# A change to a kernel

A Trainium2 kernel in Tile for eight cores. Each change is traced through the code before it is run; then its result is given, and at the end why.

## The inputs

From the reference program:

~~~python
kernel_name = 'mk_decoder_postln_d1_seqx_r4_422b66'
~~~

The reference program's inputs, by name, type and shape, before any split over the cores:

~~~text
x: bfloat16 [16, 128, 1024]
ctx_4096: bfloat16 [16, 128, 1024]
L0_attn_W_in: bfloat16 [4096, 1024]
L0_attn_conv_w: bfloat16 [2048, 4]
L0_attn_conv_b: bfloat16 [2048]
L0_attn_W_x: bfloat16 [96, 2048]
L0_attn_W_dt: bfloat16 [2048, 64]
L0_attn_b_dt: bfloat16 [2048]
L0_attn_A_log: bfloat16 [2048, 16]
L0_attn_D: bfloat16 [2048]
L0_attn_W_out: bfloat16 [1024, 2048]
L0_xattn_Wq: bfloat16 [512, 128]
L0_xattn_Wk: bfloat16 [512, 128]
L0_xattn_Wv: bfloat16 [512, 128]
L0_xattn_Wo: bfloat16 [128, 512]
L0_xattn_bo: bfloat16 [128]
L0_xattn_g: bfloat16 [1, 128, 1]
L0_ffn_router_w: bfloat16 [4, 1024]
L0_ffn_A: bfloat16 [4, 16, 1024]
L0_ffn_B: bfloat16 [4, 1024, 16]
~~~

## The kernel

This version passes the check below. Parts that the changes do not touch are left out, as marked.

~~~python
import contextlib
import math
import concourse.bass as bass
import concourse.tile as tile
from concourse import mybir
from concourse.masks import make_identity
from concourse.kernels.custom_comms.mesh import tile_mesh_allgather_device
BF = mybir.dt.bfloat16
F32 = mybir.dt.float32
ACT = mybir.ActivationFunctionType
ALU = mybir.AluOpType
AX = mybir.AxisListType
P = 128
H = 1024
DIN = 2048
KT = 16
N = 16
R = 64
NB = 2
HB = 8
def input_shard_spec():
    r = ("core_a", "core_b", "hbm")
    return {"x": (r, None, None), "ctx_4096": (r, None, None)}
def kernel(tc, ins, outs):
# ... lines 25 to 29 left out
    ):
        def st(shape, dt, name, tag=None, bufs=1):
            return cp.tile(shape, dt, name=name, tag=tag or name, bufs=bufs)
        def ps(tag, name, dt=F32, bufs=2):
            w = 512 if dt == F32 else 1024
            return pp.tile([P, w], dt, name=name, tag=tag, bufs=bufs)
        TAGS = {"pb": 2, "y": 1, "f": 1, "wo": 4}
# ... lines 37 to 40 left out
        def rps(which, name, dt=F32):
            lst, k = rot[which]
            rot[which][1] += 1
            t = lst[k % len(lst)]
            return ps(t, name, dt, TAGS[t])
        E = mybir.EngineType
# ... lines 47 to 50 left out
        WqT = st([P, 1, 512], BF, "WqT")
        WoT = st([P, 4, P], BF, "WoT")
        ctxTt = st([P, NB, HB, P], BF, "ctxTt")
        ctxT = [ctxTt[:, b] for b in range(NB)]
        wxT = st([P, KT, 96], BF, "wxT")
        ctx = st([P, NB, H], BF, "ctx")
        wv = st([P, 4, P], BF, "wv")
        smallw = st([16, 6 * P], BF, "smallw")
        alog = st([16, P, N], BF, "alog", "dB")
        wdt = st([P, KT, R], BF, "wdt")
        wdtT = st([R + 1, DIN], BF, "wdtT")
# ... lines 62 to 95 left out
        ident = st([P, P], BF, "ident")
# ... lines 97 to 109 left out
        hsel = st([P, 4, 8], BF, "hsel")
# ... lines 111 to 114 left out
        hselT = st([8, 512], BF, "hselT")
        nhselT = st([8, 512], BF, "nhselT")
# ... lines 117 to 120 left out
        NA = 2
# ... lines 122 to 127 left out
        kq = [(b, k, hf) for b in range(NB) for k in range(4) for hf in range(2)]
        def kmax():
            if kq:
                b, k, hf = kq.pop(0)
                pk = rps("pro", "kps")
                pe.matmul(pk[:], WkT[:, 0, k * P:(k + 1) * P], ctx[:, b, hf * 512:(hf + 1) * 512], start=True, stop=True)
                dve.tensor_reduce(mx2[:, b, k, hf:hf + 1], pk[:], AX.X, ALU.max)
        for _ in range(3):
            kmax()
        cvec = st([P, 6, KT], F32, "cvec")
        pt = rps("pro", "cvps", BF)
        for j in range(4):
            pe.transpose(pt[:, j * KT:(j + 1) * KT], smallw[:, 0:512].rearrange("k (p j) -> k j p", j=4)[:, j, :], ident[0:16, 0:16])
        for j in range(2):
            pe.transpose(pt[:, (4 + j) * KT:(5 + j) * KT], smallw[:, 512 + j * P:512 + (j + 1) * P], ident[0:16, 0:16])
        dve.tensor_copy(cvec[:].rearrange("p a b -> p (a b)"), pt[:, 0:6 * KT])
        for _ in range(3):
            kmax()
        nA = st([P, KT, N], F32, "nA")
        pt = rps("pro", "alps", BF)
        for n in range(N):
            pe.transpose(pt[:, n * KT:(n + 1) * KT], alog[:, :, n], ident[0:16, 0:16])
        act.activation(nA[:].rearrange("p k n -> p n k"), pt[:, 0:N * KT].rearrange("p (n k) -> p n k", n=N), ACT.Exp)
        act.preload_act_table_set("silu_and_others")
        for _ in range(2):
            kmax()
        u = st([P, KT, NB, P], BF, "u")
        cvd_t = st([P, 2, 2, 4, P], BF, "cvd_t", "gh")
        acc_t = st([P, 2, 2, NB, P], F32, "acc_t", "Cb")
        pssm = ps("y", "pssm", F32, 1)
        Dd = st([P, KT, P], BF, "Dd")
        convd = {}
        for s_ in range(1, 8, 2):
            if s_ == 5:
                pool.tensor_scalar(nA[:], nA[:], -1.0, None, ALU.mult)
            convd[s_] = cvd_t[:, (s_ // 2) % 2]
        def build_convd(s_):
            for j in range(2):
                for jj in range(4):
                    pool.tensor_scalar(convd[s_][:, j, jj, :], ident[:], cvec[:, jj, 2 * s_ + j:2 * s_ + j + 1], None, ALU.mult)
        build_convd(1)
        build_convd(3)
        def ssm_mm(kt):
            for b in range(NB):
                pe.matmul(pssm[:, b * 96:(b + 1) * 96], u[:, kt, b, :], wxT[:, kt, :], start=(kt == 0 and b == 0), stop=(kt == KT - 1), skip_group_check=True)
        def in_proj(s_):
            pi = rps("pro", "inps")
            for j in range(2):
                kt = 2 * s_ + j
                for hb in range(HB):
                    pe.matmul(pi[:, j * 256:(j + 1) * 256], win[kt // 4][:, hb, (kt % 4) * P:(kt % 4 + 1) * P], xT[:, hb, :], start=(hb == 0), stop=(hb == HB - 1))
            act.activation(xpads[s_ % 3][:, :, :, 3:], pi[:].rearrange("p (k b t) -> p k b t", k=2, b=NB), ACT.Copy)
        def conv(s_):
            xpad = xpads[s_ % 3]
            if s_ % 2:
                pc = rps("pro", "cvps2")
                for j in range(2):
                    for jj in range(4):
                        pe.matmul(pc[:, j * 256:(j + 1) * 256], convd[s_][:, j, jj, :], xpad[:, j, :, jj:jj + P], start=(jj == 0), stop=(jj == 3))
                srcs = [pc[:, j * 256:(j + 1) * 256].rearrange("p (b t) -> p b t", b=NB) for j in range(2)]
                if s_ + 4 < 8:
                    build_convd(s_ + 4)
            else:
                acc = acc_t[:, (s_ // 2) % 2]
                for j in range(2):
                    kt = 2 * s_ + j
                    dve.tensor_scalar(acc[:, j], xpad[:, j, :, 0:P], cvec[:, 0, kt:kt + 1], None, ALU.mult)
                    for jj in range(1, 4):
                        dve.scalar_tensor_tensor(acc[:, j], xpad[:, j, :, jj:jj + P], cvec[:, jj, kt:kt + 1], acc[:, j], ALU.mult, ALU.add)
                srcs = [acc[:, j] for j in range(2)]
            for j in range(2):
                kt = 2 * s_ + j
                act.activation(u[:, kt, :, :], srcs[j], ACT.Silu, bias=cvec[:, 4, kt:kt + 1])
        def wdt_tr(g4):
            pt = rps("pro", "wdtps", BF)
            for j in range(8):
                pe.transpose(pt[0:R, j * P:(j + 1) * P], wdt[:, g4 * 8 + j, :], ident[:])
            dve.tensor_copy(wdtT[0:R, g4 * 1024:(g4 + 1) * 1024], pt[0:R, :])
        for s_ in range(8):
            in_proj(s_)
            if s_ >= 1:
                conv(s_ - 1)
            kmax()
            if s_ >= 3:
                ssm_mm(2 * s_ - 6)
                ssm_mm(2 * s_ - 5)
        ssm_mm(10)
        ssm_mm(11)
        conv(7)
        act.preload_act_table_set("softplus")
        wdt_tr(0)
        ssm_mm(12)
        ssm_mm(13)
        wdt_tr(1)
        ssm_mm(14)
        ssm_mm(15)
        for kt in range(KT):
            pool.tensor_scalar(Dd[:, kt, :], ident[:], cvec[:, 5, kt:kt + 1], None, ALU.mult)
        ssm = st([P, NB, 96], F32, "ssm")
        dve.tensor_copy(ssm[:].rearrange("p b c -> p (b c)"), pssm[:, 0:192])
        sq = st([P, NB, 96], F32, "sq")
        dve.tensor_tensor(sq[:], ssm[:], ssm[:], ALU.mult)
        ssq = st([P, 3, NB], F32, "ssq")
        rms = st([P, 3, NB], F32, "rms")
        dve.tensor_reduce(ssq[:, 0, :], sq[:, :, 0:R], AX.X, ALU.add)
        dve.tensor_scalar(ssq[:, 0, :], ssq[:, 0, :], 1.0 / R, 1e-6, ALU.mult, ALU.add)
        pool.tensor_tensor(rms[:, 0, :], ssq[:, 0, :], c_mh[:, 0:2], ALU.pow)
        dve.tensor_reduce(ssq[:, 1:3, :].rearrange("p a b -> p b a"), sq[:, :, R:96].rearrange("p b (a n) -> p b a n", a=2), AX.X, ALU.add)
        dve.tensor_scalar(ssq[:, 1:3, :], ssq[:, 1:3, :], 1.0 / N, 1e-6, ALU.mult, ALU.add)
        pool.tensor_tensor(rms[:, 1:3, :].rearrange("p a b -> p (a b)"), ssq[:, 1:3, :].rearrange("p a b -> p (a b)"), c_mh[:, 0:4], ALU.pow)
        tsn = st([P, NB, R], BF, "tsn")
        Bf = st([P, NB, N], F32, "Bf")
        Cf = st([P, NB, N], BF, "Cf")
        for b in range(NB):
            dve.tensor_scalar(tsn[:, b, :], ssm[:, b, 0:R], rms[:, 0, b:b + 1], None, ALU.mult)
        pt = rps("pro", "tsps", BF)
        for b in range(NB):
            pe.transpose(pt[0:R, b * P:(b + 1) * P], tsn[:, b, :], ident[:])
        dve.tensor_copy(tsT[0:R, :, :].rearrange("p b t -> p (b t)"), pt[0:R, 0:256])
        for b in range(NB):
            dve.tensor_scalar(Cf[:, b, :], ssm[:, b, R + N:96], rms[:, 2, b:b + 1], None, ALU.mult)
        for b in range(NB):
            dve.tensor_scalar(Bf[:, b, :], ssm[:, b, R:R + N], rms[:, 1, b:b + 1], None, ALU.mult)
# ... lines 251 to 253 left out
        Cb = st([P, NB, N, P], BF, "Cb")
        dB = st([P, NB, N, P], BF, "dB")
        CT = st([32, P], BF, "CT")
        def dt_part(k2):
            pd = rps("pro", "dtps")
            for j in range(2):
                kt = 2 * k2 + j
                pe.matmul(pd[:, j * 256:(j + 1) * 256], wdtT[:, kt * P:(kt + 1) * P], tsT[:].rearrange("p b t -> p (b t)"), start=True, stop=True)
            act.activation(dt[:, 2 * k2:2 * k2 + 2, :, :].rearrange("p k b t -> p (k b t)"), pd[:], ACT.Softplus)
        def dtu_mul(k2, eng):
            eng.tensor_tensor(dtu[k2][:], dt[:, 2 * k2:2 * k2 + 2, :, :], u[:, 2 * k2:2 * k2 + 2, :, :], ALU.mult)
        def dtu_tr(k2, eng, which="fill"):
            pt = rps(which, "dtuTps", BF)
            for b in range(NB):
                for j in range(2):
                    pe.transpose(pt[:, (b * 2 + j) * P:(b * 2 + j + 1) * P], dtu[k2][:, j, b, :], ident[:])
            dtuT[k2] = st([P, NB, 256], BF, f"dtuT{k2}", "dtuT", 3)
            o, i = dtuT[k2][:], pt[:, 0:512].rearrange("p (b d) -> p b d", b=2)
            if eng is act:
                act.activation(o, i, ACT.Copy)
            else:
                eng.tensor_copy(o, i)
        def build_dB(b, q):
            for n in range(4 * q, 4 * q + 4):
                dve.tensor_scalar(dB[:, b, n, :], ident[:], Bf[:, b, n:n + 1], None, ALU.mult)
        def build_Cb(b, q, eng):
            pc = rps("fill", "cbps")
            for n in range(4):
                pe.matmul(pc[:, n * P:(n + 1) * P], onehot[:, b * N + 4 * q + n, :], CT[:], start=True, stop=True)
            o = Cb[:, b, 4 * q:4 * q + 4, :].rearrange("p n t -> p (n t)")
            if eng is act:
                act.activation(o, pc[:], ACT.Copy)
            else:
                eng.tensor_copy(o, pc[:])
        def do_a(kt, n):
            act.activation(a_buf[kt % NA][:, :, n, 1:P], dt[:, kt, :, 1:P], ACT.Exp, scale=nA[:, kt, n:n + 1])
        dt_part(0)
        pt = rps("pro", "CTps", BF)
        pe.transpose(pt[0:32, 0:P], Cf[:].rearrange("p b n -> p (b n)"), ident[:])
        build_dB(0, 0)
        dve.tensor_copy(CT[:], pt[0:32, 0:P])
        dtu_mul(0, dve)
        build_dB(0, 1)
        for k2 in range(1, 8):
            dt_part(k2)
            if k2 == 1:
                dtu_tr(0, dve)
            if k2 <= 3:
                dtu_mul(k2, pool)
        build_dB(1, 0)
        act.preload_act_table_set("exp_and_others")
        for n in range(4):
            do_a(0, n)
        build_Cb(0, 0, dve)
        build_Cb(0, 1, act)
        for n in range(4, 8):
            do_a(0, n)
        build_dB(1, 1)
        build_Cb(1, 0, dve)
        early = {
            0: [lambda: build_Cb(1, 1, act)],
            1: [lambda: build_dB(0, 2), lambda: build_Cb(0, 2, act)],
            2: [lambda: build_dB(0, 3), lambda: build_Cb(0, 3, act)],
            3: [lambda: build_dB(1, 2), lambda: build_Cb(1, 2, act), lambda: dtu_mul(4, dve)],
            4: [lambda: build_dB(1, 3), lambda: build_Cb(1, 3, act), lambda: dtu_mul(5, dve)],
            5: [lambda: dtu_mul(6, dve)],
            6: [lambda: dtu_mul(7, dve)],
        }
        gth = {}
        gh = st([P, KT, NB, P], BF, "gh")
        MT = [st([P, 4, P], BF, f"MT{b}") for b in range(NB)]
        W2 = st([P, 8, P], BF, "W2")
        rAT = st([P, HB, 68], BF, "rAT")
        BTt = st([P, H], BF, "BT", "wxT")
        BT = BTt[0:R, :]
# ... lines 329 to 338 left out
        for i in range(2):
            tr(out=woutT[i][:], in_=ins["L0_attn_W_out"][i * 512:(i + 1) * 512, :])
        def gate(k2):
            box = []
            def part(z):
                j, hh = z // 2, z % 2
                if z == 0:
                    box.append(rps("fill", "gtps"))
                pi = box[0]
                kt = 2 * k2 + j
                for hb in range(hh * 4, hh * 4 + 4):
                    pe.matmul(pi[:, j * 256:(j + 1) * 256], wing[kt // 4][:, hb, (kt % 4) * P:(kt % 4 + 1) * P], xT[:, hb, :], start=(hb == 0), stop=(hb == HB - 1))
                if z == 3:
                    act.activation(gh[:, 2 * k2:2 * k2 + 2, :, :].rearrange("p k b t -> p (k b t)"), pi[:], ACT.Copy, scale=0.5)
            return [lambda z=z: part(z) for z in range(4)]
        def gtanh(k2):
            gth[k2] = st([P, 512], BF, f"gth{k2}", "gth", 2)
            act.activation(gth[k2][:], gh[:, 2 * k2:2 * k2 + 2, :, :].rearrange("p k b t -> p (k b t)"), ACT.Tanh)
        def f_w2(o2_):
            pw = rps("fill", "w2ps")
            for k in range(4):
                pe.matmul(pw[:, k * P:(k + 1) * P], wv[o2_ * 64:o2_ * 64 + 64, k, :], WoT[o2_ * 64:o2_ * 64 + 64, k, :], start=True, stop=True)
            act.activation(W2[:].rearrange("p (k o) c -> p o k c", o=2)[:, o2_], pw[:].rearrange("p (k c) -> p k c", k=4), ACT.Copy)
        def f_misc():
            dve.tensor_scalar(gsc[:], gg[:], math.sqrt(128.0), None, ALU.mult)
            dve.tensor_tensor(bog[:], bo[:], gsc[:], ALU.mult)
            dve.tensor_copy(bof[:], bo[:])
            pt = rps("fill", "hselps", BF)
            for k in range(4):
                pe.transpose(pt[0:8, k * P:(k + 1) * P], hsel[:, k, :], ident[:])
            act.activation(hselT[:], pt[0:8, 0:512], ACT.Copy)
            act.activation(nhselT[:], pt[0:8, 0:512], ACT.Copy, scale=-1.0)
        def f_rA():
            pt = rps("fill", "rAps", BF)
            for hb in range(HB):
                pe.transpose(pt[:, hb * 68:(hb + 1) * 68], rA[0:68, hb * P:(hb + 1) * P], ident[0:68, 0:68])
            act.activation(rAT[:].rearrange("p a b -> p (a b)"), pt[:, 0:HB * 68], ACT.Copy)
        def f_BT():
            pt = rps("fill", "BTps", BF)
            for hb in range(HB):
                pe.transpose(pt[0:R, hb * P:(hb + 1) * P], Bn[:, hb, :, :].rearrange("p e r -> p (e r)"), ident[:])
            act.activation(BT, pt[0:R, :], ACT.Copy, scale=4.0)
        def ctx_items(b):
            mxb = st([P, 4], BF, f"mxb{b}")
            nmx = st([1, 512], BF, f"nmx{b}", "nmx", 1)
            kh = st([P, HB, 512], BF, f"kh{b}", "kh")
            G = st([P, 512], BF, f"G{b}", "G", 1)
            rks = st([P, 4], F32, f"rks{b}")
            def f0():
                dve.tensor_tensor(mxb[:], mx2[:, b, :, 0], mx2[:, b, :, 1], ALU.max)
                pt = rps("fill", "mxps", BF)
                for k in range(4):
                    pe.transpose(pt[0:1, k * P:(k + 1) * P], mxb[:, k:k + 1], ident[:])
                act.activation(nmx[:], pt[0:1, 0:512], ACT.Copy, scale=-1.0)
            def f1(t8):
                pk = rps("fill", "khps")
                pe.matmul(pk[:], ctx[:, b, t8 * P:(t8 + 1) * P], WkT[:, 0, :], start=True, stop=False)
                pe.matmul(pk[:], ones[0:1, :], nmx[:], start=False, stop=True)
                act.activation(kh[:, t8, :], pk[:], ACT.Exp)
            box = []
            def f2(hh):
                if hh == 0:
                    box.append(rps("fill", "gps"))
                for t8 in range(hh * 4, hh * 4 + 4):
                    pe.matmul(box[0][:], ctxT[b][:, t8, :], kh[:, t8, :], start=(t8 == 0), stop=(t8 == 7))
                if hh == 1:
                    act.activation(G[:], box[0][:], ACT.Copy)
            def f3():
                pks = rps("fill", "ksps")
                for k in range(4):
                    for t8 in range(8):
                        pe.matmul(pks[:, k:k + 1], kh[:, t8, k * P:(k + 1) * P], ones[:, 0:1], start=(t8 == 0), stop=(t8 == 7))
                dve.reciprocal(rks[:], pks[:, 0:4])
                dve.tensor_scalar(rks[:], rks[:], 64 ** -0.5, None, ALU.mult)
            def f4():
                pm = rps("fill", "mps")
                for h in range(8):
                    k, o = h // 2, (h % 2) * 64
                    pe.matmul(pm[o:o + 64, k * P:(k + 1) * P], G[:, h * 64:(h + 1) * 64], W2[:, h, :], start=True, stop=True)
                for k in range(4):
                    act.activation(MT[b][:, k, :], pm[:, k * P:(k + 1) * P], ACT.Copy, scale=rks[:, k:k + 1])
            return [f0] + [(lambda t8=t8: f1(t8)) for t8 in range(8)] + [lambda: f2(0), lambda: f2(1), f3, f4]
        ev = []
        for k2 in range(1, 8):
            ev.append((16 * k2 - 9 - (k2 > 4) * 4 * (k2 - 4), lambda k2=k2: dtu_tr(k2, act, "fill" if k2 < 5 else "f")))
        for k2 in range(8):
            for z, f in enumerate(gate(k2)):
                ev.append((3 + 7.5 * k2 + 1.8 * z, f))
            ev.append((16 * k2 + 10, lambda k2=k2: gtanh(k2)))
        misc = [lambda: f_w2(0), lambda: f_w2(1), f_misc] + ctx_items(0) + ctx_items(1) + [f_rA, f_BT]
        for i_, f in enumerate(misc):
            ev.append((7.5 + 1.8 * i_, f))
        ev.sort(key=lambda z: z[0])
        WO0 = 68
        yg = gh
        NU = KT * 8
        LAG = 5
        def unit(i):
            kt, w = i // 8, i % 8
            p, z = w // 2, w % 2
            hf, b = (p // 2, p % 2) if kt < KT - 1 else (p % 2, p // 2)
            return kt, hf, b, 2 * hf + z
        pbt, hct, wo = {}, {}, []
        ybank = ps("y", "ybank", F32, 1)
        xtok = st([P, NB, H], BF, "xtok", "ctx")
        def do_b(i):
            kt, hf, b, q = unit(i)
            pbt[i] = ps("pb", "pbps", F32, 2)
            pe.matmul(pbt[i][:], dtuT[kt // 2][:, b, (kt % 2) * P:(kt % 2 + 1) * P], dB[:, b, 4 * q:4 * q + 4, :], start=True, stop=True)
        hbox = []
        def do_scan(i):
            kt, hf, b, q = unit(i)
            if i % 2 == 0:
                hbox.append(st([P, 1024], BF, "h", "h", 3))
            h = hbox[-1]
            z = i % 2
# ... lines 455 to 464 left out
        def ycols(kt, b):
            return (kt % 2) * 256 + b * P
        def do_nsum(i):
            kt, hf, b, q = unit(i)
            if i % 8 == 0:
                c = ycols(kt, 0)
                pe.matmul(ybank[:, c:c + 256], Dd[:, kt, :], u[:, kt, :, :], start=True, stop=False, skip_group_check=True)
            hc = hct.pop(i)
            c = ycols(kt, b)
            for n in range(4):
                pe.matmul(ybank[:, c:c + P], ident[:], hc[:, n * P:(n + 1) * P], start=False, stop=(q == 3 and n == 3), skip_group_check=True)
        def do_gate(kt, b0, nb, eng):
            t2 = st([P, 256], BF, "t2", "t2", 2)
            c = ycols(kt, b0)
            g0 = (kt % 2) * 256 + b0 * P
            dve.scalar_tensor_tensor(t2[:, 0:nb * P], gth[kt // 2][:, g0:g0 + nb * P], 1.0, ybank[:, c:c + nb * P], ALU.add, ALU.mult)
            eng.tensor_tensor(yg[:, kt, b0:b0 + nb, :].rearrange("p b t -> p (b t)"), t2[:, 0:nb * P], gh[:, kt, b0:b0 + nb, :].rearrange("p b t -> p (b t)"), ALU.mult)
        def wo_start():
            for b in range(NB):
                for hf in range(2):
                    t = ps("wo", f"wops{b}{hf}", F32, 4)
                    pe.matmul(t[:], ident[:], xtok[:, b, hf * 512:(hf + 1) * 512], start=True, stop=False)
                    wo.append(t)
        def wo_mm(kt, z):
            b, hf = z // 2, z % 2
            pe.matmul(wo[z][:], yg[:, kt, b, :], woutT[hf][:, kt, :], start=False, stop=(kt == KT - 1))
        wk = 0
        do_b(0)
        for i in range(NU):
# ... lines 494 to 496 left out
            do_scan(i)
            for f in early.pop(i, []):
                f()
            if kt == 0 and w < 2:
                for n in range(8 + 4 * w, 12 + 4 * w):
                    do_a(0, n)
            if kt + 1 < KT:
                do_a(kt + 1, 2 * w)
                do_a(kt + 1, 2 * w + 1)
            if i - LAG >= 0:
                do_nsum(i - LAG)
            while ev and i >= ev[0][0]:
                ev.pop(0)[1]()
            if i == WO0 - 2:
                sp.dma_start(out=xtok[:], in_=x_in[:, :, :].rearrange("b t h -> t b h"))
            if w == LAG and kt >= 1:
                do_gate(kt - 1, 0, NB, pool)
            if i == WO0:
                wo_start()
            elif i > WO0:
                for _ in range(2 if i > NU - 8 else 1):
                    if wk // 4 <= (i - LAG - 2) // 8 - 1 and wk < 4 * (KT - 1):
                        wo_mm(wk // 4, wk % 4)
                        wk += 1
        while ev:
            ev.pop(0)[1]()
        act.preload_act_table_set("natural_log_exp_and_others")
        L_ = KT - 1
        for i in range(NU - LAG, NU - 4):
            do_nsum(i)
        do_gate(L_, 0, 1, dve)
        while wk < 4 * (KT - 1):
            wo_mm(wk // 4, wk % 4)
            wk += 1
        wo_mm(L_, 0)
        wo_mm(L_, 1)
        for i in range(NU - 4, NU):
            do_nsum(i)
        do_gate(L_, 1, 1, dve)
        wo_mm(L_, 2)
        wo_mm(L_, 3)
        HF = [slice(0, 512), slice(512, 1024)]
        x12 = st([P, 4, H], BF, "x12", "dB")
        x1 = [x12[:, b, :] for b in range(NB)]
        x2 = [x12[:, 2 + b, :] for b in range(NB)]
        et = st([P, 2, 4, 512], BF, "et", "Cb")
        et2 = st([P, 2, 4, 512], BF, "et2", "u")
        t8k = st([P, 4, H], BF, "t8k", "dt")
        o2t = st([P, 4, 2, 512], BF, "o2t", "kh")
        rst = st([P, 2, 512], BF, "rst", "W2")
        lst = st([P, 2, 512], F32, "lst", "ctxTt")
        rnt = st([P, 4, 512], F32, "rnt", "abuf0")
        mt2 = st([P, NB, H], BF, "mt2", "wdtT")
        def ln_stats(st6, src, hf):
            dve.bn_stats(st6[:, hf, :], src)
        def ln_scale(st6, b, tag):
            mv = st([P, 2], F32, f"mv{tag}{b}")
            dve.bn_aggr(mv[:], st6[:].rearrange("p a b -> p (a b)"))
            lv = st([P, 3], F32, f"lv{tag}{b}")
            act.activation(lv[:, 0:1], mv[:, 1:2], ACT.Ln, bias=c_eps[:, 0:1])
            act.activation(lv[:, 1:2], lv[:, 0:1], ACT.Exp, scale=-0.5)
            dve.tensor_scalar(lv[:, 2:3], mv[:, 0:1], lv[:, 1:2], -1.0, ALU.mult, ALU.mult)
            return mv, lv
        def ln_apply(lv, out_ap, src, eng, mv):
            if eng is act:
                act.activation(out_ap, src, ACT.Identity, bias=lv[:, 2:3], scale=lv[:, 1:2])
            else:
                dve.tensor_scalar(out_ap, src, mv[:, 0:1], lv[:, 1:2], ALU.subtract, ALU.mult)
        r2 = {}
        st6b = [st([P, 2, 6], F32, f"st6b{b}") for b in range(NB)]
        def ln1(b):
            st6 = st([P, 2, 6], F32, f"st6a{b}")
            for hf in range(2):
                ln_stats(st6, wo[b * 2 + hf][:], hf)
            mv, lv = ln_scale(st6, b, "a")
            yield
            for hf in range(2):
                ln_apply(lv, x1[b][:, HF[hf]], wo[b * 2 + hf][:], act if hf == 0 else dve, mv)
            yield
        def half(b, hf):
            sl = HF[hf]
            e = (et if b == 0 else et2)[:, hf]
            o2, sq2 = o2t[:, b * 2 + hf, 0, :], o2t[:, b * 2 + hf, 1, :]
            rn = rnt[:, b * 2 + hf, :]
            rs = rst[0:8, hf, :]
            ls = lst[0:8, hf, :]
            m = mt2[0:8, b, sl]
            nmax = st([P, 4, 8], BF, f"nmax{b}{hf}")
            for t4 in range(4):
                t8 = hf * 4 + t4
                pq = rps("any", "qps")
                pe.matmul(pq[:], x1[b][:, t8 * P:(t8 + 1) * P], WqT[:, 0, :], start=True, stop=True)
                dve.tensor_reduce(nmax[:, t4, :], pq[:].rearrange("p (h d) -> p h d", h=8), AX.X, ALU.max)
            yield
            pt = rps("any", "mxT", BF)
            for t4 in range(4):
                pe.transpose(pt[0:8, t4 * P:(t4 + 1) * P], nmax[:, t4, :], ident[:])
            act.activation(m, pt[0:8, 0:512], ACT.Copy)
            yield
            for k in range(4):
                pq = rps("any", "q2ps")
                pe.matmul(pq[:], WqT[:, 0, k * P:(k + 1) * P], x1[b][:, sl], start=True, stop=False)
                pe.matmul(pq[:], nhselT[:, k * P:(k + 1) * P], m, start=False, stop=True)
                act.activation(e[:, k, :], pq[:], ACT.Exp)
            yield
            psm = rps("any", "smps")
            for k in range(4):
                pe.matmul(psm[0:8, :], hsel[:, k, :], e[:, k, :], start=(k == 0), stop=(k == 3))
            act.activation(ls, psm[0:8, :], ACT.Ln)
            act.activation(rs, ls, ACT.Exp, scale=-1.0)
            yield
            for k in range(4):
                pr = rps("any", "rbps")
                pe.matmul(pr[:], hselT[:, k * P:(k + 1) * P], rs, start=True, stop=True)
                dve.tensor_tensor(e[:, k, :], pr[:], e[:, k, :], ALU.mult)
            yield
            po = rps("any", "o2ps")
            for k in range(4):
                pe.matmul(po[:], MT[b][:, k, :], e[:, k, :], start=(k == 0), stop=(k == 3))
            act.activation(sq2, po[:], ACT.Square, bias=bof[:])
            act.activation(o2, po[:], ACT.Identity, bias=bog[:], scale=gsc[:])
            yield
            pn = rps("any", "nps")
            pe.matmul(pn[:], ones[:], sq2, start=True, stop=True)
            act.activation(rn, pn[:], ACT.Ln)
            act.activation(rn, rn, ACT.Exp, scale=-0.5)
            dve.scalar_tensor_tensor(o2, rn, 1e12, o2, ALU.min, ALU.mult)
            yield
            pr = rps("any", "r2ps")
            pe.matmul(pr[:], ident[:], x1[b][:, sl], start=True, stop=False)
            pe.matmul(pr[:], ident[:], o2, start=False, stop=True)
            ln_stats(st6b[b], pr[:], hf)
            r2[b, hf] = pr
            yield
        def post(b):
            mv, lv = ln_scale(st6b[b], b, "b")
            yield
            for hf in range(2):
                ln_apply(lv, x2[b][:, HF[hf]], r2[b, hf][:], act if hf == 0 else dve, mv)
            pt = rps("any", "x2T", BF)
            for hb in range(HB):
                pe.transpose(pt[:, hb * P:(hb + 1) * P], x2[b][:, hb * P:(hb + 1) * P], ident[:])
            x2T = t8k[:, b, :].rearrange("p (a c) -> p a c", a=HB)
            act.activation(t8k[:, b, 0:512], pt[:, 0:512], ACT.Copy)
            dve.tensor_copy(t8k[:, b, 512:1024], pt[:, 512:1024])
            yield
            pl = rps("any", "lmps")
            for hb in range(HB):
                pe.matmul(pl[:, 0:68], x2T[:, hb, :], rAT[:, hb, :], start=(hb == 0), stop=(hb == HB - 1))
            lm = st([P, 68], F32, f"lm{b}")
            dve.tensor_copy(lm[:], pl[:, 0:68])
            lg = lm[:, 64:68]
            nm = st([P, 4], F32, f"nm{b}")
            dve.tensor_reduce(nm[:, 0:1], lg, AX.X, ALU.max, negate=True)
            ex = st([P, 4], F32, f"ex{b}")
            act.activation(ex[:], lg, ACT.Exp, bias=nm[:, 0:1])
            l_j = lg.unsqueeze(1).to_broadcast([P, 4, 4])
            l_e = lg.unsqueeze(2).to_broadcast([P, 4, 4])
            gt = st([P, 4, 4], F32, f"gt{b}")
            eq = st([P, 4, 4], F32, f"eq{b}")
            dve.tensor_tensor(eq[:], l_j, l_e, ALU.is_equal)
            dve.tensor_tensor(gt[:], l_j, l_e, ALU.is_gt)
            dve.tensor_tensor(eq[:], eq[:], trilt[:], ALU.mult)
            dve.tensor_tensor(gt[:], gt[:], eq[:], ALU.add)
            rk = st([P, 4], F32, f"rk{b}")
            dve.tensor_reduce(rk[:], gt[:], AX.X, ALU.add)
            gv = st([P, 4], F32, f"gv{b}")
            dve.scalar_tensor_tensor(gv[:], rk[:], 1.5, ex[:], ALU.is_lt, ALU.mult)
            yield
            dve.tensor_reduce(nm[:, 1:2], gv[:], AX.X, ALU.add)
            dve.reciprocal(nm[:, 2:3], nm[:, 1:2])
            gm = st([P, 4, 16], BF, f"gm{b}")
            dve.scalar_tensor_tensor(gm[:], lm[:, 0:64].rearrange("p (e r) -> p e r", e=4), nm[:, 2:3], gv[:].unsqueeze(2).to_broadcast([P, 4, 16]), ALU.mult, ALU.mult)
            yield
            pt = rps("any", "gmT", BF)
            pe.transpose(pt[0:R, 0:P], gm[:].rearrange("p e r -> p (e r)"), ident[:])
            gmT = st([R, P], BF, f"gmT{b}")
            dve.tensor_copy(gmT[:], pt[0:R, 0:P])
            yield
            st6 = st([P, 2, 6], F32, f"st6c{b}")
            r3 = []
            for hf in range(2):
                pd = rps("any", "dlps")
                pe.matmul(pd[:], ident[:], x2[b][:, HF[hf]], start=True, stop=False)
                pe.matmul(pd[:], gmT[:], BT[:, HF[hf]], start=False, stop=True)
                ln_stats(st6, pd[:], hf)
                r3.append(pd)
            yield
            mv, lv = ln_scale(st6, b, "c")
            mine = t8k[:, 2 + b, :]
            for hf in range(2):
                ln_apply(lv, mine[:, HF[hf]], r3[hf][:], act if hf == 0 else dve, mv)
            yield
        def run(gens):
            return [g for g in gens if next(g, 1) is None]
        l0, l1 = ln1(0), ln1(1)
        run([l0])
        run([l0, l1])
        h00, h01, h10, h11 = half(0, 0), half(0, 1), half(1, 0), half(1, 1)
        run([h00, l1])
        live = [h00, h01]
        step = 0
        p0 = p1 = None
        done0 = done1 = False
        while live or p0 is None or p1 is None:
            live = run(live)
            step += 1
            if step == 1:
                live.append(h10)
            if step == 2:
                live.append(h11)
            if p0 is None and (0, 0) in r2 and (0, 1) in r2:
                p0 = post(0)
                live.append(p0)
            if p1 is None and (1, 0) in r2 and (1, 1) in r2:
                p1 = post(1)
                live.append(p1)
        ms.close()
        for b in range(NB):
            mine = t8k[:, 2 + b, :]
# ... lines 717 to 723 left out
~~~

## The check

Each version is built for the chip and then run in the instruction-level simulator with its race detector on. The run must end, and the outputs must be finite and agree with the reference within bounds. A version can fail by a data race, a semaphore race, a deadlock, NaN or inf, wrong values, a read of memory that it has not written, or a refusal by the build. The simulator fills memory that was never written with NaN and refuses most reads of bytes that still belong to an earlier tile. Tile gives a tile its slot at its first write; tiles of one tag take their slots in the order in which the code first writes them, while other ready work may be reordered; a deadlock over slots is found when the kernel is built.

## Change 1, to the kernel above

~~~diff
--- before.py
+++ after.py
@@ -141,16 +141,15 @@
         for j in range(2):
             pe.transpose(pt[:, (4 + j) * KT:(5 + j) * KT], smallw[:, 512 + j * P:512 + (j + 1) * P], ident[0:16, 0:16])
         dve.tensor_copy(cvec[:].rearrange("p a b -> p (a b)"), pt[:, 0:6 * KT])
-        for _ in range(3):
+        for _ in range(4):
             kmax()
         nA = st([P, KT, N], F32, "nA")
-        pt = rps("pro", "alps", BF)
-        for n in range(N):
-            pe.transpose(pt[:, n * KT:(n + 1) * KT], alog[:, :, n], ident[0:16, 0:16])
-        act.activation(nA[:].rearrange("p k n -> p n k"), pt[:, 0:N * KT].rearrange("p (n k) -> p n k", n=N), ACT.Exp)
-        act.preload_act_table_set("silu_and_others")
-        for _ in range(2):
-            kmax()
+        def neg_a():
+            pt = rps("pro", "alps", BF)
+            for n in range(N):
+                pe.transpose(pt[:, n * KT:(n + 1) * KT], alog[:, :, n], ident[0:16, 0:16])
+            act.activation(nA[:].rearrange("p k n -> p n k"), pt[:, 0:N * KT].rearrange("p (n k) -> p n k", n=N), ACT.Exp)
+            act.preload_act_table_set("silu_and_others")
         u = st([P, KT, NB, P], BF, "u")
         cvd_t = st([P, 2, 2, 4, P], BF, "cvd_t", "gh")
         acc_t = st([P, 2, 2, NB, P], F32, "acc_t", "Cb")
@@ -158,8 +157,6 @@
         Dd = st([P, KT, P], BF, "Dd")
         convd = {}
         for s_ in range(1, 8, 2):
-            if s_ == 5:
-                pool.tensor_scalar(nA[:], nA[:], -1.0, None, ALU.mult)
             convd[s_] = cvd_t[:, (s_ // 2) % 2]
         def build_convd(s_):
             for j in range(2):
@@ -205,9 +202,13 @@
             dve.tensor_copy(wdtT[0:R, g4 * 1024:(g4 + 1) * 1024], pt[0:R, :])
         for s_ in range(8):
             in_proj(s_)
+            if s_ == 0:
+                neg_a()
             if s_ >= 1:
                 conv(s_ - 1)
             kmax()
+            if s_ == 2:
+                kmax()
             if s_ >= 3:
                 ssm_mm(2 * s_ - 6)
                 ssm_mm(2 * s_ - 5)
@@ -221,6 +222,7 @@
         wdt_tr(1)
         ssm_mm(14)
         ssm_mm(15)
+        pool.tensor_scalar(nA[:], nA[:], -1.0, None, ALU.mult)
         for kt in range(KT):
             pool.tensor_scalar(Dd[:, kt, :], ident[:], cvec[:, 5, kt:kt + 1], None, ALU.mult)
         ssm = st([P, NB, 96], F32, "ssm")
@@ -236,7 +238,7 @@
         dve.tensor_scalar(ssq[:, 1:3, :], ssq[:, 1:3, :], 1.0 / N, 1e-6, ALU.mult, ALU.add)
         pool.tensor_tensor(rms[:, 1:3, :].rearrange("p a b -> p (a b)"), ssq[:, 1:3, :].rearrange("p a b -> p (a b)"), c_mh[:, 0:4], ALU.pow)
         tsn = st([P, NB, R], BF, "tsn")
-        Bf = st([P, NB, N], F32, "Bf")
+        Bf = st([P, NB, N], BF, "Bf")
         Cf = st([P, NB, N], BF, "Cf")
         for b in range(NB):
             dve.tensor_scalar(tsn[:, b, :], ssm[:, b, 0:R], rms[:, 0, b:b + 1], None, ALU.mult)
@@ -274,8 +276,8 @@
             else:
                 eng.tensor_copy(o, i)
         def build_dB(b, q):
-            for n in range(4 * q, 4 * q + 4):
-                dve.tensor_scalar(dB[:, b, n, :], ident[:], Bf[:, b, n:n + 1], None, ALU.mult)
+            qs = slice(4 * q, 4 * q + 4)
+            dve.tensor_tensor(dB[:, b, qs, :], ident[:].unsqueeze(1).to_broadcast([P, 4, P]), Bf[:, b, qs].unsqueeze(2).to_broadcast([P, 4, P]), ALU.mult)
         def build_Cb(b, q, eng):
             pc = rps("fill", "cbps")
             for n in range(4):
@@ -290,34 +292,32 @@
         dt_part(0)
         pt = rps("pro", "CTps", BF)
         pe.transpose(pt[0:32, 0:P], Cf[:].rearrange("p b n -> p (b n)"), ident[:])
-        build_dB(0, 0)
         dve.tensor_copy(CT[:], pt[0:32, 0:P])
         dtu_mul(0, dve)
-        build_dB(0, 1)
+        build_dB(0, 0)
         for k2 in range(1, 8):
             dt_part(k2)
-            if k2 == 1:
-                dtu_tr(0, dve)
-            if k2 <= 3:
+            if k2 == 3:
+                dtu_tr(0, dve, "pro")
+                build_dB(0, 1)
+                build_dB(1, 0)
+            if k2 < 7:
                 dtu_mul(k2, pool)
-        build_dB(1, 0)
         act.preload_act_table_set("exp_and_others")
         for n in range(4):
             do_a(0, n)
         build_Cb(0, 0, dve)
-        build_Cb(0, 1, act)
+        build_dB(1, 1)
         for n in range(4, 8):
             do_a(0, n)
-        build_dB(1, 1)
-        build_Cb(1, 0, dve)
+        build_Cb(0, 1, dve)
         early = {
-            0: [lambda: build_Cb(1, 1, act)],
+            0: [lambda: build_Cb(1, 0, act), lambda: build_Cb(1, 1, act)],
             1: [lambda: build_dB(0, 2), lambda: build_Cb(0, 2, act)],
-            2: [lambda: build_dB(0, 3), lambda: build_Cb(0, 3, act)],
-            3: [lambda: build_dB(1, 2), lambda: build_Cb(1, 2, act), lambda: dtu_mul(4, dve)],
-            4: [lambda: build_dB(1, 3), lambda: build_Cb(1, 3, act), lambda: dtu_mul(5, dve)],
-            5: [lambda: dtu_mul(6, dve)],
-            6: [lambda: dtu_mul(7, dve)],
+            2: [lambda: build_dB(0, 3), lambda: build_Cb(0, 3, dve)],
+            3: [lambda: build_dB(1, 2), lambda: build_Cb(1, 2, act)],
+            4: [lambda: build_dB(1, 3), lambda: build_Cb(1, 3, act)],
+            5: [lambda: dtu_mul(7, dve)],
         }
         gth = {}
         gh = st([P, KT, NB, P], BF, "gh")
@@ -369,67 +369,68 @@
             act.activation(hselT[:], pt[0:8, 0:512], ACT.Copy)
             act.activation(nhselT[:], pt[0:8, 0:512], ACT.Copy, scale=-1.0)
         def f_rA():
-            pt = rps("fill", "rAps", BF)
+            pt = rps("f", "rAps", BF)
             for hb in range(HB):
                 pe.transpose(pt[:, hb * 68:(hb + 1) * 68], rA[0:68, hb * P:(hb + 1) * P], ident[0:68, 0:68])
             act.activation(rAT[:].rearrange("p a b -> p (a b)"), pt[:, 0:HB * 68], ACT.Copy)
         def f_BT():
-            pt = rps("fill", "BTps", BF)
+            pt = rps("f", "BTps", BF)
             for hb in range(HB):
                 pe.transpose(pt[0:R, hb * P:(hb + 1) * P], Bn[:, hb, :, :].rearrange("p e r -> p (e r)"), ident[:])
             act.activation(BT, pt[0:R, :], ACT.Copy, scale=4.0)
-        def ctx_items(b):
+        def ctx_items(b, wh):
             mxb = st([P, 4], BF, f"mxb{b}")
             nmx = st([1, 512], BF, f"nmx{b}", "nmx", 1)
             kh = st([P, HB, 512], BF, f"kh{b}", "kh")
-            G = st([P, 512], BF, f"G{b}", "G", 1)
+            G = st([P, 512], BF, f"G{b}", "smallw", 1)
             rks = st([P, 4], F32, f"rks{b}")
             def f0():
                 dve.tensor_tensor(mxb[:], mx2[:, b, :, 0], mx2[:, b, :, 1], ALU.max)
-                pt = rps("fill", "mxps", BF)
+                pt = rps(wh, "mxps", BF)
                 for k in range(4):
                     pe.transpose(pt[0:1, k * P:(k + 1) * P], mxb[:, k:k + 1], ident[:])
                 act.activation(nmx[:], pt[0:1, 0:512], ACT.Copy, scale=-1.0)
             def f1(t8):
-                pk = rps("fill", "khps")
+                pk = rps(wh, "khps")
                 pe.matmul(pk[:], ctx[:, b, t8 * P:(t8 + 1) * P], WkT[:, 0, :], start=True, stop=False)
                 pe.matmul(pk[:], ones[0:1, :], nmx[:], start=False, stop=True)
                 act.activation(kh[:, t8, :], pk[:], ACT.Exp)
             box = []
             def f2(hh):
                 if hh == 0:
-                    box.append(rps("fill", "gps"))
+                    box.append(rps(wh, "gps"))
                 for t8 in range(hh * 4, hh * 4 + 4):
                     pe.matmul(box[0][:], ctxT[b][:, t8, :], kh[:, t8, :], start=(t8 == 0), stop=(t8 == 7))
                 if hh == 1:
                     act.activation(G[:], box[0][:], ACT.Copy)
             def f3():
-                pks = rps("fill", "ksps")
+                pks = rps(wh, "ksps")
                 for k in range(4):
                     for t8 in range(8):
                         pe.matmul(pks[:, k:k + 1], kh[:, t8, k * P:(k + 1) * P], ones[:, 0:1], start=(t8 == 0), stop=(t8 == 7))
                 dve.reciprocal(rks[:], pks[:, 0:4])
                 dve.tensor_scalar(rks[:], rks[:], 64 ** -0.5, None, ALU.mult)
             def f4():
-                pm = rps("fill", "mps")
+                pm = rps(wh, "mps")
                 for h in range(8):
                     k, o = h // 2, (h % 2) * 64
                     pe.matmul(pm[o:o + 64, k * P:(k + 1) * P], G[:, h * 64:(h + 1) * 64], W2[:, h, :], start=True, stop=True)
                 for k in range(4):
                     act.activation(MT[b][:, k, :], pm[:, k * P:(k + 1) * P], ACT.Copy, scale=rks[:, k:k + 1])
             return [f0] + [(lambda t8=t8: f1(t8)) for t8 in range(8)] + [lambda: f2(0), lambda: f2(1), f3, f4]
+        WO0 = 66
         ev = []
         for k2 in range(1, 8):
-            ev.append((16 * k2 - 9 - (k2 > 4) * 4 * (k2 - 4), lambda k2=k2: dtu_tr(k2, act, "fill" if k2 < 5 else "f")))
+            ev.append((16 * k2 - 9, lambda k2=k2: dtu_tr(k2, act, "fill" if k2 < 5 else "f")))
         for k2 in range(8):
             for z, f in enumerate(gate(k2)):
-                ev.append((3 + 7.5 * k2 + 1.8 * z, f))
-            ev.append((16 * k2 + 10, lambda k2=k2: gtanh(k2)))
-        misc = [lambda: f_w2(0), lambda: f_w2(1), f_misc] + ctx_items(0) + ctx_items(1) + [f_rA, f_BT]
-        for i_, f in enumerate(misc):
-            ev.append((7.5 + 1.8 * i_, f))
+                ev.append((5 + 7 * k2 + 1.75 * z, f))
+            ev.append((16 * k2 + 11.5, lambda k2=k2: gtanh(k2)))
+        for i_, f in enumerate([lambda: f_w2(0), lambda: f_w2(1), f_misc] + ctx_items(0, "fill")):
+            ev.append((11 + 3 * i_, f))
+        for i_, f in enumerate(ctx_items(1, "f") + [f_rA, f_BT]):
+            ev.append((WO0 + 4 + 3.4 * i_ - (1.7 if i_ == 10 else 0), f))
         ev.sort(key=lambda z: z[0])
-        WO0 = 68
         yg = gh
         NU = KT * 8
         LAG = 5
@@ -440,7 +441,7 @@
             return kt, hf, b, 2 * hf + z
         pbt, hct, wo = {}, {}, []
         ybank = ps("y", "ybank", F32, 1)
-        xtok = st([P, NB, H], BF, "xtok", "ctx")
+        xtok = st([P, NB, H], BF, "xtok", "wdtT")
         def do_b(i):
             kt, hf, b, q = unit(i)
             pbt[i] = ps("pb", "pbps", F32, 2)
@@ -503,7 +504,7 @@
             if kt + 1 < KT:
                 do_a(kt + 1, 2 * w)
                 do_a(kt + 1, 2 * w + 1)
-            if i - LAG >= 0:
+            if 0 <= i - LAG < NU - 6:
                 do_nsum(i - LAG)
             while ev and i >= ev[0][0]:
                 ev.pop(0)[1]()
@@ -518,12 +519,13 @@
                     if wk // 4 <= (i - LAG - 2) // 8 - 1 and wk < 4 * (KT - 1):
                         wo_mm(wk // 4, wk % 4)
                         wk += 1
+            if i == NU - 2:
+                do_nsum(NU - 6)
+                do_nsum(NU - 5)
         while ev:
             ev.pop(0)[1]()
         act.preload_act_table_set("natural_log_exp_and_others")
         L_ = KT - 1
-        for i in range(NU - LAG, NU - 4):
-            do_nsum(i)
         do_gate(L_, 0, 1, dve)
         while wk < 4 * (KT - 1):
             wo_mm(wk // 4, wk % 4)
@@ -532,21 +534,19 @@
         wo_mm(L_, 1)
         for i in range(NU - 4, NU):
             do_nsum(i)
-        do_gate(L_, 1, 1, dve)
-        wo_mm(L_, 2)
-        wo_mm(L_, 3)
+        def last_gate():
+            do_gate(L_, 1, 1, dve)
+            wo_mm(L_, 2)
+            wo_mm(L_, 3)
         HF = [slice(0, 512), slice(512, 1024)]
         x12 = st([P, 4, H], BF, "x12", "dB")
         x1 = [x12[:, b, :] for b in range(NB)]
         x2 = [x12[:, 2 + b, :] for b in range(NB)]
-        et = st([P, 2, 4, 512], BF, "et", "Cb")
-        et2 = st([P, 2, 4, 512], BF, "et2", "u")
+        eT = [st([P, 4, H], BF, "eT0", "Cb"), st([P, 4, H], BF, "eT1", "u")]
         t8k = st([P, 4, H], BF, "t8k", "dt")
         o2t = st([P, 4, 2, 512], BF, "o2t", "kh")
-        rst = st([P, 2, 512], BF, "rst", "W2")
-        lst = st([P, 2, 512], F32, "lst", "ctxTt")
         rnt = st([P, 4, 512], F32, "rnt", "abuf0")
-        mt2 = st([P, NB, H], BF, "mt2", "wdtT")
+        rrt = st([P, NB, H], F32, "rrt", "abuf1")
         def ln_stats(st6, src, hf):
             dve.bn_stats(st6[:, hf, :], src)
         def ln_scale(st6, b, tag):
@@ -562,7 +562,7 @@
                 act.activation(out_ap, src, ACT.Identity, bias=lv[:, 2:3], scale=lv[:, 1:2])
             else:
                 dve.tensor_scalar(out_ap, src, mv[:, 0:1], lv[:, 1:2], ALU.subtract, ALU.mult)
-        r2 = {}
+        r2 = set()
         st6b = [st([P, 2, 6], F32, f"st6b{b}") for b in range(NB)]
         def ln1(b):
             st6 = st([P, 2, 6], F32, f"st6a{b}")
@@ -573,46 +573,44 @@
             for hf in range(2):
                 ln_apply(lv, x1[b][:, HF[hf]], wo[b * 2 + hf][:], act if hf == 0 else dve, mv)
             yield
+        def item(b, t8):
+            pq = rps("any", "qps")
+            nmax = st([P, 8], BF, f"nmax{b}{t8}", "nmax", 4)
+            pe.matmul(pq[:], x1[b][:, t8 * P:(t8 + 1) * P], WqT[:, 0, :], start=True, stop=True, skip_group_check=True)
+            dve.tensor_reduce(nmax[:], pq[:].rearrange("p (h d) -> p h d", h=8), AX.X, ALU.max)
+            yield
+            pt = rps("any", "mxT", BF)
+            m = st([8, P], BF, f"m{b}{t8}", "m8", 4)
+            pe.transpose(pt[0:8, 0:P], nmax[:], ident[:])
+            act.activation(m[:], pt[0:8, 0:P], ACT.Copy)
+            yield
+            ee = st([P, 2, 512], BF, f"ee{b}{t8}", "h", 3)
+            pe.matmul(pq[:], m[:], nhselT[:], start=False, stop=True, skip_group_check=True)
+            act.activation(ee[:, 0, :], pq[:], ACT.Exp)
+            yield
+            rs = st([P, 2, 8], F32, f"rs{b}{t8}", "rs", 4)
+            e3 = ee[:, 0, :].rearrange("p (h d) -> p h d", h=8)
+            dve.tensor_reduce(rs[:, 0, :], e3, AX.X, ALU.add)
+            dve.reciprocal(rs[:, 1, :], rs[:, 0, :])
+            pool.tensor_tensor(ee[:, 1, :].rearrange("p (h d) -> p h d", h=8), e3, rs[:, 1, :].unsqueeze(2).to_broadcast([P, 8, 64]), ALU.mult)
+            yield
+            yield
+            pt = rps("any", "eTps", BF)
+            for k in range(4):
+                pe.transpose(pt[:, k * P:(k + 1) * P], ee[:, 1, k * P:(k + 1) * P], ident[:])
+            o, i_ = eT[b][:, :, t8 * P:(t8 + 1) * P], pt[:, 0:512].rearrange("p (k n) -> p k n", k=4)
+            if t8 % 2 == 0:
+                act.activation(o, i_, ACT.Copy)
+            else:
+                dve.tensor_copy(o, i_)
+            yield
         def half(b, hf):
             sl = HF[hf]
-            e = (et if b == 0 else et2)[:, hf]
             o2, sq2 = o2t[:, b * 2 + hf, 0, :], o2t[:, b * 2 + hf, 1, :]
             rn = rnt[:, b * 2 + hf, :]
-            rs = rst[0:8, hf, :]
-            ls = lst[0:8, hf, :]
-            m = mt2[0:8, b, sl]
-            nmax = st([P, 4, 8], BF, f"nmax{b}{hf}")
-            for t4 in range(4):
-                t8 = hf * 4 + t4
-                pq = rps("any", "qps")
-                pe.matmul(pq[:], x1[b][:, t8 * P:(t8 + 1) * P], WqT[:, 0, :], start=True, stop=True)
-                dve.tensor_reduce(nmax[:, t4, :], pq[:].rearrange("p (h d) -> p h d", h=8), AX.X, ALU.max)
-            yield
-            pt = rps("any", "mxT", BF)
-            for t4 in range(4):
-                pe.transpose(pt[0:8, t4 * P:(t4 + 1) * P], nmax[:, t4, :], ident[:])
-            act.activation(m, pt[0:8, 0:512], ACT.Copy)
-            yield
-            for k in range(4):
-                pq = rps("any", "q2ps")
-                pe.matmul(pq[:], WqT[:, 0, k * P:(k + 1) * P], x1[b][:, sl], start=True, stop=False)
-                pe.matmul(pq[:], nhselT[:, k * P:(k + 1) * P], m, start=False, stop=True)
-                act.activation(e[:, k, :], pq[:], ACT.Exp)
-            yield
-            psm = rps("any", "smps")
-            for k in range(4):
-                pe.matmul(psm[0:8, :], hsel[:, k, :], e[:, k, :], start=(k == 0), stop=(k == 3))
-            act.activation(ls, psm[0:8, :], ACT.Ln)
-            act.activation(rs, ls, ACT.Exp, scale=-1.0)
-            yield
-            for k in range(4):
-                pr = rps("any", "rbps")
-                pe.matmul(pr[:], hselT[:, k * P:(k + 1) * P], rs, start=True, stop=True)
-                dve.tensor_tensor(e[:, k, :], pr[:], e[:, k, :], ALU.mult)
-            yield
             po = rps("any", "o2ps")
             for k in range(4):
-                pe.matmul(po[:], MT[b][:, k, :], e[:, k, :], start=(k == 0), stop=(k == 3))
+                pe.matmul(po[:], MT[b][:, k, :], eT[b][:, k, sl], start=(k == 0), stop=(k == 3))
             act.activation(sq2, po[:], ACT.Square, bias=bof[:])
             act.activation(o2, po[:], ACT.Identity, bias=bog[:], scale=gsc[:])
             yield
@@ -620,19 +618,18 @@
             pe.matmul(pn[:], ones[:], sq2, start=True, stop=True)
             act.activation(rn, pn[:], ACT.Ln)
             act.activation(rn, rn, ACT.Exp, scale=-0.5)
+            yield
             dve.scalar_tensor_tensor(o2, rn, 1e12, o2, ALU.min, ALU.mult)
-            yield
-            pr = rps("any", "r2ps")
-            pe.matmul(pr[:], ident[:], x1[b][:, sl], start=True, stop=False)
-            pe.matmul(pr[:], ident[:], o2, start=False, stop=True)
-            ln_stats(st6b[b], pr[:], hf)
-            r2[b, hf] = pr
+            pool.tensor_tensor(rrt[:, b, sl], o2, x1[b][:, sl], ALU.add)
+            yield
+            ln_stats(st6b[b], rrt[:, b, sl], hf)
+            r2.add((b, hf))
             yield
         def post(b):
             mv, lv = ln_scale(st6b[b], b, "b")
             yield
             for hf in range(2):
-                ln_apply(lv, x2[b][:, HF[hf]], r2[b, hf][:], act if hf == 0 else dve, mv)
+                ln_apply(lv, x2[b][:, HF[hf]], rrt[:, b, HF[hf]], act if hf == 0 else dve, mv)
             pt = rps("any", "x2T", BF)
             for hb in range(HB):
                 pe.transpose(pt[:, hb * P:(hb + 1) * P], x2[b][:, hb * P:(hb + 1) * P], ident[:])
@@ -691,26 +688,34 @@
             return [g for g in gens if next(g, 1) is None]
         l0, l1 = ln1(0), ln1(1)
         run([l0])
-        run([l0, l1])
-        h00, h01, h10, h11 = half(0, 0), half(0, 1), half(1, 0), half(1, 1)
-        run([h00, l1])
-        live = [h00, h01]
-        step = 0
-        p0 = p1 = None
-        done0 = done1 = False
-        while live or p0 is None or p1 is None:
+        last_gate()
+        run([l0])
+        live = []
+        tick = 0
+        queue = [(b, t8) for b in range(NB) for t8 in range(8)]
+        nfin = {}
+        posted = set()
+        while queue or live or len(posted) < NB:
             live = run(live)
-            step += 1
-            if step == 1:
-                live.append(h10)
-            if step == 2:
-                live.append(h11)
-            if p0 is None and (0, 0) in r2 and (0, 1) in r2:
-                p0 = post(0)
-                live.append(p0)
-            if p1 is None and (1, 0) in r2 and (1, 1) in r2:
-                p1 = post(1)
-                live.append(p1)
+            if queue:
+                b, t8 = queue.pop(0)
+                g = item(b, t8)
+                next(g)
+                def fin(g=g, b=b, hf=t8 // 4):
+                    yield from g
+                    nfin[b, hf] = nfin.get((b, hf), 0) + 1
+                live.append(fin())
+            if tick < 2:
+                run([l1])
+            for b in range(NB):
+                for hf in range(2):
+                    if nfin.get((b, hf)) == 4:
+                        nfin[b, hf] = 0
+                        live.insert(0, half(b, hf))
+                if b not in posted and (b, 0) in r2 and (b, 1) in r2:
+                    posted.add(b)
+                    live.insert(0, post(b))
+            tick += 1
         ms.close()
         for b in range(NB):
             mine = t8k[:, 2 + b, :]
~~~

### Trace

1. Hunks in order.
   - `kmax()` 3→4. The `nA` transposes and Exp move into `neg_a()`, called after `in_proj(0)`; its negation moves after `ssm_mm(15)`. One `kmax()` is added at `s_ == 2`.
   - `Bf` becomes BF; `build_dB` becomes one broadcast `tensor_tensor`.
   - `dtu_mul(4..6)` go to `pool`. `dtu_tr(0)`, `build_dB` and `build_Cb` calls are reordered; `early` changes.
   - `f_rA`, `f_BT` and `ctx_items(1)` go to PSUM tag "f"; `G` goes to "smallw"; events are retimed; `WO0` becomes 66.
   - `xtok` goes from "ctx" to "wdtT".
   - `do_nsum(122)` and `do_nsum(123)` move to i = 126; the last gate becomes `last_gate()`.
   - The tail: `eT` on "Cb" and "u", `rrt` on "abuf1", `ee` on "h", per-block `item`, shorter `half`, a new driver loop.

2. Does `mx2` stay fully written? `kq` has 2·4·2 = 16 entries. Before: 3+3+2+8 = 16. After: 3+4+8+1 = 16. It closes, with the last pop at s_ = 7.

3. Is `nA` negated exactly once, between Exp and use? Exp runs in `neg_a`, the multiply follows `ssm_mm(15)`, and `do_a(0, n)` comes later. `alog` shares "dB", whose next tile is first written in `build_dB(0, 0)`, after `neg_a`. The silu preload comes before `conv(0)`; the ACT Copy in `in_proj(0)` is a function that the Trainium skill, on ScalarE, puts in every table set.

4. Does the BF `Bf` change values? The diagonal of `dB` was bf16(1·Bf); now `Bf` is rounded first and multiplied by 1, giving the same bits. `Bf` ceases to be a scalar operand; shapes are [P,4,P] for both broadcasts and the output, all in SBUF from partition 0. Legal.

5. Is every `dB` and `Cb` block written before use? For kt < KT − 1, `unit` gives w = 0..7 as (b,q) = 00, 01, 10, 11, 02, 03, 12, 13. `dB` 00, 01, 10, 11 are built before the loop; 02 at i=1, 03 at i=2, 12 at i=3, 13 at i=4, for units 4, 5, 6, 7. `Cb` 00 and 01 are built before the loop, 10 and 11 at i=0 for units 2 and 3, 02 at i=1, 03 at i=2, 12 at i=3, 13 at i=4. The `do_b` lookahead is left out, but one unit ahead needs 02 at i=3, which holds. The `Cb` reads sit in the left-out part of `do_scan`; each build precedes its own unit.

6. `dtu`: k2 = 0..6 are multiplied in the prologue and 7 at i=5. `dtu_tr(0)` stands after `dtu_mul(0)`, `dtu_tr(1)` at i=7, `dtu_tr(7)` at 103. The pool operands `dt`, `u`, `dtu` must be SBUF, as the pool has no PSUM port; `dt` shares "dt" with `t8k`, and `u` is an `st` tile. `dtuT` has 3 slots; `dtu_tr(3)` at 39 needs tile 0, last read by units below 16.

7. Gate timing. `gate(k2)` ends at 10.25+7·k2, `gtanh` comes at 16·k2+11.5, and `do_gate(2·k2)` at 16·k2+13. For k2=0: 11, 12, 13. For k2=7: 60, 124, 125. Events run before `do_gate` in an iteration. `gth` has two slots: tile k2 is last read at 16·k2+21, and k2+2 is written at 16·k2+44. Closed.

8. Does any "fill" tile meet the four long-lived `wo` tiles at i=66? Last fill uses: gate 59.25, `dtu_tr(4)` 55, `ctx_items(0)` index 15 at 56. All are earlier.

9. The single "f" slot: `ctx_items(1)` holds it from `f2(0)` (100.6) to `f2(1)` (104 − 1.7 = 102.3). `dtu_tr(6)` is at 87 and `dtu_tr(7)` at 103. At i=103 the sorted list pops 102.3 first, then 103, so no "f" tile is asked for while the box is open. The −1.7 closes what would have been a slot conflict.

10. Reused slots. `kh0` is last read in `f3(0)` at 53; `kh1` is first written at 73.4. `G0` is last read at 56, `G1` written at 102.3; `smallw` holds 1536 bytes against 1024 and is last read while `cvec` is made, among printed lines. `ctx` is now read until about 98, so `xtok`, loaded at i=64, had to leave it; `wdtT` is 4096 bytes, as is `xtok`, and is last read by `dt_part(7)`.

11. `do_nsum`: the loop covers 0..121 (i=126 gives 121), then 122 and 123 at i=126 after `do_scan(126)`; 124..127 follow the loop. Each index occurs once. For kt=15, units 120..123 are b=0, which `do_gate(L_, 0, 1, dve)` reads.

12. The item's PSUM: `start=True` writes all 512 columns, DVE takes the maximum, then `m`×`nhselT` with `start=False` adds. The Trainium skill, on PSUM, says a matmul without `first_mm` adds where the bit is set, and engine reads leave bits alone. `pq` owns its bank, so no other start clears the bits. K is 8 on both operands, and the output [128,512] subtracts the per-head maximum. The same bf16 maximum serves the whole head, so normalising cancels its rounding.

13. Layout: `ee` is [column, head·64]; sums run over 64, as `hsel` did. Transposing 128 columns k yields `eT[b][:, k, t8·P:]`, the old `e` layout. `eT` is 8192 bytes, as are `Cb` and `u`.

14. Slots of the item: `ee` has 3, 2048 bytes like `h`. Item k takes one at tick k+2 and is transposed at k+5; item k+3 asks at k+5, and older items stand earlier in `live`. `nmax`, `m8` and `rs` need one to two of 4.

15. Can the "any" rotation deadlock? `pq(k)` waits for `mxT(k)`, one tick later. Between them come `eTps` of an older item and a few `half` or `post` tiles. A cycle can arise if `mxT(k)`, or another tile written before the `start=False` matmul into `pq(k)`, has to take the slot of `pq(k)`. The `rot` lists are left out, so the distance cannot be counted fully. The `r2` tiles formerly held in PSUM are gone, which eases pressure. A residual doubt.

16. Driver: an item ends at tick k+6, and the fourth end inserts `half`. `l1` runs at ticks 0 and 1, after `last_gate()`; `x1[1]` is first read at tick 8. `rrt` is fully written by both halves before `post`; the pool add takes SBUF only. "abuf1" takes 8192 bytes after the last scan, as `rnt` does on "abuf0", if that tag exists; its definition is left out.

17. No fault is found. The riskiest access is the late accumulation into `pq`, closed by its private bank and set bits; next is the "f" slot, closed by 102.3 before 103. The unseen rotation lists leave a small chance of deadlock. The forecast is a pass.

Verdict before the run: it passes the check (chance of passing: 82 in 100).

### Result

The version passed the check.

## Why change 1 passed

A near version deadlocked:

~~~text
concourse.bass_interp.DeadlockException: Deadlock detected!
Tile dtuTps_2326 (needed by I-2327, InstMatmult from kernel.py::272) is waiting for a slot of tag 'f' of pool 'psum' (bufs=1); all of that tag's slots are held by gps_2295.
If the tiles on a line above must be live at the same time, raise bufs= for their tag or give some of them another tag.
Core 0, ins I-2328, InstMatmult from kernel.py::272 deadlocked waiting for instruction I-2327, InstMatmult from kernel.py::272 to start in instruction I-2328
Core 0, ins I-2329, InstMatmult from kernel.py::272 deadlocked waiting for instruction I-2327, InstMatmult from kernel.py::272 to start in instruction I-2329
[cut]
~~~

From that version to this one:

~~~diff
--- before.py
+++ after.py
@@ -158,6 +158,4 @@
         convd = {}
         for s_ in range(1, 8, 2):
-            if s_ == 5:
-                pool.tensor_scalar(nA[:], nA[:], -1.0, None, ALU.mult)
             convd[s_] = cvd_t[:, (s_ // 2) % 2]
         def build_convd(s_):
@@ -225,4 +223,5 @@
         ssm_mm(14)
         ssm_mm(15)
+        pool.tensor_scalar(nA[:], nA[:], -1.0, None, ALU.mult)
         for kt in range(KT):
             pool.tensor_scalar(Dd[:, kt, :], ident[:], cvec[:, 5, kt:kt + 1], None, ALU.mult)
@@ -431,5 +430,5 @@
             ev.append((11 + 3 * i_, f))
         for i_, f in enumerate(ctx_items(1, "f") + [f_rA, f_BT]):
-            ev.append((WO0 + 4 + 3.4 * i_, f))
+            ev.append((WO0 + 4 + 3.4 * i_ - (1.7 if i_ == 10 else 0), f))
         ev.sort(key=lambda z: z[0])
         yg = gh
~~~

The weak place is tag "f", which has one slot: `TAGS = {"pb": 2, "y": 1, "f": 1, "wo": 4}`. `ctx_items(1, "f")` takes a tile in `f2(0)` and reads it for the last time in `f2(1)`, so that tile spans two events. `f2(0)` is index 9, at 70 + 30.6 = 100.6. `f2(1)` is index 10, at 104 without the offset.

`dtu_tr(7)` is due at 16·7 − 9 = 103, also on "f". In the near version it pops between the two: its transposes need the slot, while the `act.activation(G[:], box[0][:], ACT.Copy)` that would free it comes later in the code. The message names exactly this pair: `dtuTps_2326` waits, and the slot is held by `gps_2295`.

In this version `- (1.7 if i_ == 10 else 0)` puts `f2(1)` at 102.3. Both events first satisfy `i >= ev[0][0]` at i = 103, and the sort runs 102.3 before 103, so `G` is copied out before `dtuTps` is first written. Rule: a tile waits until a slot of its tag is released, as the message shows; with one slot, on an engine held to code order, no second tile may be written ahead of work that the first one's last read needs.

The near version also negated `nA` inside the `convd` loop, before `neg_a()` in code order. The deadlock arose in building, so the effect of that order was not run.

On a chip. No chip run of this version is shown, and a pass in the simulator leaves that open.

The trace in hindsight. The forecast was right. Step 9 decided it: 100.6, 102.3 and 103 recount correctly, and it names the −1.7 as what prevents the conflict. Step 3 closes the `nA` order, the other differing place.

Step 14 is loose where it says "`nmax`, `m8` and `rs` need one to two of 4": in code order the older item reads its `nmax` and `m8` tile before the next item writes its own, and `rs` is written and read within one tick, so one slot of each would serve.

Step 15 rested on the left-out `rot` lists; the pass settles its slot doubt. Steps 5 and 16 leaned on left-out parts of `do_scan` and the "abuf1" definition; the pass settles these for the simulator only.

To carry over. When events sorted by time share a PSUM tag with one slot, list every tile that stays live across two events and check that no other event taking that tag sorts between them.
